# A change to a kernel

A Trainium2 kernel in raw Bass. Each change is traced through the code before it is run; then its result is given, and at the end why.

## The inputs

From the reference program:

~~~python
kernel_name = 'mk_conv_seq_d2_conv_nchw128_4f1c5e'
~~~

The reference program's inputs, by name, type and shape:

~~~text
x: float32 [4, 128, 64, 64]
L0_conv_norm_w: float32 [128]
L0_conv_norm_b: float32 [128]
L0_conv_qkv_w: float32 [384, 128]
L0_conv_qkv_b: float32 [384]
L0_conv_proj_w: float32 [128, 128]
L0_conv_proj_b: float32 [128]
L1_conv_w1: float32 [128, 128, 3, 3]
L1_conv_g1: float32 [128]
L1_conv_b1: float32 [128]
L1_conv_w_off: float32 [18, 128, 3, 3]
L1_conv_b_off: float32 [18]
L1_conv_w2: float32 [128, 128, 3, 3]
L1_conv_g2: float32 [128]
L1_conv_b2: float32 [128]
~~~

## The kernel

This version passes the check below. Parts that the changes do not touch are left out, as marked.

~~~python
import math
import concourse.bass as bass
from concourse import mybir
from contextlib import ExitStack
F32 = mybir.dt.float32
F16 = mybir.dt.float16
I32 = mybir.dt.int32
ALU = mybir.AluOpType
ACT = mybir.ActivationFunctionType
AX = mybir.AxisListType
B, C, HH, WW = 4, 128, 64, 64
N = HH * WW
NG_SIZE = C // 32
EPS = 1e-5
NCH = N // 512
# ... lines 16 to 19 left out
KT = CH // 128
# ... lines 21 to 25 left out
TAPS = 9
NOFF = 2 * TAPS
OPEN = 64
TW = 4
GROUPS = B * N // 128
GPI = N // 128
HALF = 16
NHALF = GROUPS // HALF
WR = TW + 2 + 2 * 2
WC = 12
KW = WR * WC
REACH = 2.0
SY = 2 * 6 + 1
SX = 2 * 5 + 1
PASSES = SY * SX
SLOTS = WW // TW + 2
PITCH = TW * SLOTS
GUARD = 64
IMG_ROWS = HH + 2
ROWS = 448
ZREP = ROWS * PITCH * 2 * C // (128 * 768)
NBUF = 4
# ... lines 48 to 55 left out
W_ALL = W_2 + TAPS * C
H_2 = 3 * C
H_ALL = H_2 + TAPS * C
Q_STEP = {0: 1, 2: 2, 3: 3}
K_ID, K_GRP, K_JR = 0, 128, 256
# ... lines 61 to 76 stand in the diff
    with ctx:
        def sem(name):
            return ctx.enter_context(nc.semaphore(name))
        def sb_in(scope, name, shape, dt):
            return scope.enter_context(nc.sbuf_tensor(name, shape, dt))
        WF = sb_in(ctx, "weights_f32", [128, W_ALL], F32)
        WH = sb_in(ctx, "weights_hi", [128, H_ALL], F16)
        WL = sb_in(ctx, "weights_lo", [128, H_ALL], F16)
# ... lines 85 to 91 stand in the diff
        l0 = ExitStack()
        XIN = sb_in(l0, "x_image", [128, N], F32)
        HNh = sb_in(l0, "h_hi", [128, N], F16)
        HNl = sb_in(l0, "h_lo", [128, N], F16)
        Qh = sb_in(l0, "q_hi", [128, 2, N], F16)
# ... lines 97 to 101 left out
        P = sb_in(l0, "probs", [128, CPT, CH], F32)
# ... lines 103 to 115 left out
        ST6 = sb_in(l0, "gn_stats", [128, NCH, 6], F32)
        l0.close()
        l1 = ExitStack()
        Y = sb_in(l1, "y1_then_z", [128, B, N], F32)
        OFF = sb_in(l1, "offsets", [128, B * 32, NOFF], F32)
# ... lines 121 to 135 stand in the diff
        VH = sb_in(l1e, "conv1_in_hi", [128, 4, HH + 2, WW // 2], F16)
        VL = sb_in(l1e, "conv1_in_lo", [128, 4, HH + 2, WW // 2], F16)
# ... lines 138 to 148 stand in the diff
        SOh = sb_in(l1b, "sampled_hi", [128, 2, TAPS, 128], F16)
        SOl = sb_in(l1b, "sampled_lo", [128, 2, TAPS, 128], F16)
        l1b.close()
        l1c = ExitStack()
# ... lines 153 to 155 left out
        PS = ctx.enter_context(nc.psum_tensor("psum", [128, 8, 512], F32))
        s_w = sem("weights_loaded")
        s_wb = sem("conv_weights_loaded")
        s_wc = sem("conv_weights_split")
        s_xq = [sem(f"first_image_loaded{i}") for i in range(4)]
        s_k = sem("constants_loaded")
        s_kl = sem("late_constants_loaded")
        s_zf = sem("zero_rows_stored")
        s_open = sem("opened")
        s_set = sem("setup_steps")
        s_wh = sem("weights_hi_ready")
        s_ws = sem("weights_ready")
        s_bp = sem("bias_product")
        s_pz = sem("pool_cleared")
        s_x = sem("image_loaded")
        s_tr = [sem(f"probs_dma_transposed{i}") for i in range(CPT)]
        s_xr = [sem(f"residual_loaded{i}") for i in range(2)]
        s_xo = [sem(f"x1_stored{i}") for i in range(2)]
# ... lines 174 to 179 stand in the diff
            gn="gn_steps", gs="gn_stats_ready", gp="gn_product", rs="gn_rstd", h32="h_affine", hh="h_hi_ready", hl="h_lo_ready",
            qkv="qkv_product", evh="qkv_hi_ready", evl="qkv_lo_ready",
            S="scores", mx="chunk_max", nb="exp_bias_ready", exp="chunk_exp", nm="row_max", al="factor_ready", ph="probs_hi_ready", pl="probs_lo_ready",
            T="probs_transposed", hi="probsT_hi_ready", lo="probsT_lo_ready",
            av="values", oc="values_added", rc="sum_inverse_ready", on="attn_rows_ready", ft="attn_transposed", x1="x1_ready",
            wg="conv1_w_steps", vf="conv1_in_ready", chi="conv1_in_hi_ready", clo="conv1_in_lo_ready", cv="conv1", m1="conv1_copied",
            eo="conv1_pair_ready", ye="y1_ready", bs="y1_stats",
            hA="h1_ready", hp="h1_split", of="offset_conv", oe="offset_rows_ready", ot="offset_transposed",
            ocp="offset_copied", xt="h1_transposed", xth="h1T_hi_ready", xe="h1T_ready",
# ... lines 189 to 200 stand in the diff
            return nc.Fori(start, end, engines=[eng.engine], hint_back_edge=True)
        block = ctx.enter_context(nc.Block())
        @block.sync
        def _(sp):
# ... lines 205 to 207 left out
            sp.dma_start(CN[:, :], consts[:, 0:K_LO]).then_inc(s_k, 16)
# ... lines 209 to 238 left out
            with sp.Fori(0, B) as b:
                for rb in range(NCH):
                    after(sp, "vf", b * NCH + (rb - 3))
                    rows = x1_dram[b, :, 512 * rb:512 * rb + 512].rearrange("c (r w) -> c r w", w=WW)
                    sp.dma_start(XC[:, rb % 4, :, 1:WW + 1], rows).then_inc(s_xc[rb % 4], 16)
                    if rb < 7:
# ... lines 245 to 247 left out
                        sp.dma_start(zeros[:, zs, :], ZT[:, None, :].to_broadcast([128, ZREP // 28, 768])).then_inc(s_zf, 16)
            sp.dma_start(CL[:, :], consts[:, K_LO:K_ALL]).then_inc(s_kl, 16)
            sp.wait_ge(s_zf, 16 * 28)
            for b in range(B):
                for rb in range(NCH):
                    after(sp, "xe", b * NCH + (rb + 1))
                    for r in range(TW):
# ... lines 255 to 279 stand in the diff
                sp.dma_start(FX[:, i, :], x1_dram[i // 4, :, 1024 * (i % 4):1024 * (i % 4) + 1024]).then_inc(s_fx[i // 4], 16)
            for i in range(4 * B):
                after(sp, "fa", i + 1)
                sp.dma_start(out[i // 4, :, 1024 * (i % 4):1024 * (i % 4) + 1024], FX[:, i, :]).then_inc(s_fo, 16)
            sp.wait_ge(s_fo, 4 * B * 16)
        @block.gpsimd
        def _(po):
            for k in s:
                po.sem_inc(s[k], OPEN)
            for k in s_xo + s_xs + s_tr:
                po.sem_inc(k, OPEN)
            po.sem_inc(s_open, 1)
# ... lines 292 to 299 left out
            for c in range(NCH):
                xc = XIN[:, 512 * c:512 * c + 512]
                po.tensor_scalar(xc, xc, SM[:, 16:17], SM[:, 18:19], ALU.mult, ALU.add).then_inc(s["h32"], 1)
            po.wait_ge(s_wb, 16)
            woff = WF[:, W_OFF:W_1].rearrange("p (k o) -> p k o", k=TAPS)
            po.tensor_scalar(OW[:, 0, :, 0:NOFF], woff, 1.0, None, ALU.mult).then_inc(s_wc, 1)
            po.tensor_scalar(WH[:, H_2:H_ALL], WF[:, W_2:W_ALL], 1.0, None, ALU.mult).then_inc(s_wc, 1)
# ... lines 307 to 348 left out
            po.memset(XC[:, :, :, WW + 1:WW + 2], 0.0).then_inc(s_pz, 1)
            for t in (VH, VL):
                po.memset(t[:, :, 0, :], 0.0)
                po.memset(t[:, :, HH + 1, :], 0.0).then_inc(s_pz, 1)
            po.memset(ZT[:, :], 0.0).then_inc(s_pz, 1)
            po.wait_ge(s_pz, 5)
            def conv1_in(b, rb):
# ... lines 356 to 362 left out
                po.tensor_tensor(VF[:, rb % 4, 3, :, :], ends[1][:, 1], ends[1][:, 0], ALU.subtract).then_inc(s["vf"], 1)
# ... lines 364 to 366 left out
            for t in (PDh, PDl):
                po.memset(t[:, 0, :], 0.0)
                po.memset(t[:, HH + 1, :], 0.0)
                po.memset(t[:, 1:HH + 1, 0:1], 0.0)
# ... lines 371 to 381 stand in the diff
                    po.tensor_tensor(HX[:, hb, :, :, :],
                                     CN[:, K_JR:K_JC].rearrange("p (k j) -> p k j", k=TAPS)[:, None, :, :].to_broadcast([128, HALF, TAPS, WR]),
                                     OFF[:, bass.ds(q0, HALF), 0:TAPS][:, :, :, None].to_broadcast([128, HALF, TAPS, WR]),
                                     ALU.subtract).then_inc(s["hd"], 1)
                else:
                    po.tensor_tensor(HY[:, hb, :, :, :],
                                     CN[:, K_JC:K_LO].rearrange("p (k j) -> p k j", k=TAPS)[:, None, :, :].to_broadcast([128, HALF, TAPS, WC]),
                                     OFF[:, bass.ds(q0, HALF), TAPS:NOFF][:, :, :, None].to_broadcast([128, HALF, TAPS, WC]),
                                     ALU.subtract).then_inc(s["hd"], 1)
            def interp(q, hb, g):
                after(po, "tt", q * 3 - 3)
                for a in range(WC // TW):
                    last = po.tensor_tensor(SS[:, g % 2, :, WR * TW * a:WR * TW * a + WR * TW].rearrange("p k (j x) -> p k j x", j=WR),
# ... lines 395 to 415 stand in the diff
        def _(act):
            act.wait_ge(s_open, 1)
            act.wait_ge(s_set, 2)
            act.activation(WH[:, 0:H_2], WF[:, 0:H_2], ACT.Copy).then_inc(s_wh, 1)
            def unit(b, t, par, j, scores, late2, late4, final, phase):
                U = b * CPI + t * CPT + j
                T_ = b * QT + t
                if final and j == 0:
                    after(act, "rc", T_ - 1)
                    after(act, "ft", T_ - 2)
                    act.activation(ON[:, :], ACC[:, par, 0:128], ACT.Copy, scale=RC[:, par, :]).then_inc(s["on"], 1)
# ... lines 427 to 430 left out
                if late2:
# ... lines 432 to 434 left out
                    act.activation(PTh[k][:, :, :].rearrange("p m q -> p (m q)"), PS[:, 4 + j % 2, 0:CH - 128 * DT[k]],
                                   ACT.Copy).then_inc(s["hi"], 1)
                if scores:
# ... lines 438 to 441 left out
                    act.activation(P[:, j, :], sc, ACT.Exp, bias=NB[:, par, j:j + 1]).then_inc(s["exp"], 1)
# ... lines 443 to 454 left out
            def qkv_hi(b, c, kind, bank):
# ... lines 456 to 459 left out
                else:
                    dst = (Qh, Kh)[kind][:, b % 2, 512 * c:512 * c + 512]
                    bias = SM[:, 2:3] if kind == 0 else vec(V_BK)
# ... lines 463 to 479 left out
            def conv1_copy(m, rb):
                after(act, "cv", m + 1)
                after(act, "eo", 2 * m - 2)
                act.activation(S1[:, rb % 2, :], PS[:, 2 * (rb % 4) + 1, 0:256], ACT.Copy).then_inc(s["m1"], 1)
# ... lines 484 to 495 left out
            def h1_staged(m, par):
                after(act, "xt", m + 1)
                act.wait_ge(s_xs[par], (m - par) * 32 + OPEN)
                src = PS[:, 4 + par, :].rearrange("p (t c) -> p t c", c=C)
                act.activation(XS[:, par, :, 0:C], src, ACT.Copy).then_inc(s["xth"], 1)
            def offset_rows(m, par):
                after(act, "of", m + 1)
                after(act, "ot", m - 1)
                for y in range(2):
                    band = slice(256 * y, 256 * y + 256)
                    dst = OE[:, par, band].rearrange("p (t r x) -> p t r x", r=TW, x=TW)
                    src = PS[:, par, band].rearrange("p (r t x) -> p t r x", r=TW, x=TW)
                    last = act.activation(dst, src, ACT.Identity, bias=vec(V_BO))
                last.then_inc(s["oe"], 1)
            def offset_pixels(m, par):
# ... lines 511 to 517 stand in the diff
                        after(act, "hp", n - 3)
                        after(act, "xt", n - 3)
                        ys = Y[:, bass.ds(b, 1), 512 * rb:512 * rb + 512].rearrange("p a n -> p (a n)")
                        act.activation(HT[:, rb % 4, :], ys, ACT.Relu, scale=SM[:, 13:14], bias=SM[:, 15:16]).then_inc(s["hA"], 1)
                    if rb < NCH + 2 and (rb >= 2 or not first):
                        h1_staged(n - 2, rb % 2)
                    if rb < NCH + 3 and (rb >= 3 or not first):
# ... lines 525 to 538 stand in the diff
                    after(act, "mm", q * 3 - 3)
                src = PS[0:KW, i, 0:384].rearrange("p (k t x) -> p k t x", k=3, t=8)
                dst = STh[0:KW, g % 2, :, 3 * i:3 * i + 3, :].rearrange("p t k x -> p k t x")
                act.activation(dst, src, ACT.Copy).then_inc(s["th"], 1)
            def sampled(q, g, i):
                t0, nt = SECT[i]
                after(act, "mm", q * 3 + (i + 1))
                if i == 0:
                    after(act, "c2", q - 1)
# ... lines 548 to 578 stand in the diff
                    half_image(u * 2 + 2, 0, False, False)
# ... lines 580 to 585 stand in the diff
                act.activation(FX[:, i, :], FX[:, i, :], ACT.Relu, bias=SM[:, 25:26]).then_inc(s["fa"], 1)
        @block.vector
        def _(ve):
            step = [0]
            def link(ins):
                step[0] += 1
                ins.then_inc(s_set, 1)
                ve.wait_ge(s_set, step[0])
# ... lines 594 to 602 left out
            ve.tensor_tensor(SM[:, 3:4], PS[:, 7, 0:1], vec(V_BP), ALU.add).then_inc(s_ws, 1)
            ve.wait_ge(s_ws, 1)
            def unit(b, t, par, j, scores, late2, late4, final, phase):
                U = b * CPI + t * CPT + j
                T_ = b * QT + t
                if scores:
                    after(ve, "S", U + 1)
                    sc = PS[:, 2 * (j % 2):2 * (j % 2) + 2, :].rearrange("p a n -> p (a n)")
                    ve.tensor_reduce(NM[:, par, j:j + 1], sc, AX.X, ALU.max, negate=True).then_inc(s["mx"], 1)
# ... lines 612 to 628 left out
            def values_add(b, U, T_, par, j):
                after(ve, "av", U + 1)
                acc = ACC[:, par, 0:129]
                src = PS[:, 6 + j % 2, 0:129]
# ... lines 633 to 649 left out
            def gn_stats(b, c):
                if c % 2 == 0:
                    ve.wait_ge(s_xq[c // 2], 16)
                ins = ve.bn_stats(ST6[:, c, :], XIN[:, 512 * c:512 * c + 512])
# ... lines 654 to 764 left out
            lstep = [0]
            def l1(ins):
                lstep[0] += 1
                ins.then_inc(s["l1"], 1)
                after(ve, "l1", lstep[0])
# ... lines 770 to 773 left out
                after(ve, "l1p", sem_n)
# ... lines 775 to 782 left out
            def offset_finish(b, step):
                f0 = b * FIN
                od = OFF[:, bass.ds(b * GPI, GPI), :]
                if step == 0:
                    after(ve, "ocp", b * NCH + NCH)
                    ins = ve.tensor_tensor(od, od, low, ALU.max)
                elif step == 1:
                    after(ve, "fin", f0 + 1)
                    ins = ve.tensor_tensor(od, od, HIGH[:, :, :], ALU.min)
                else:
                    after(ve, "fin", f0 + 2)
                    ins = ve.tensor_reduce(SM[:, bass.ds(b + 48, 1)], od, AX.XY, ALU.max, apply_absolute_value=True)
                ins.then_inc(s["fin"], 1)
            def h1_split(b, rbs, first):
                for rb in rbs:
                    n = b * NCH + rb
                    if rb < NCH:
# ... lines 800 to 805 left out
                        ve.tensor_tensor(PDl[w], ht, PDh[w], ALU.subtract).then_inc(s["hp"], 1)
                    if rb >= 2 or not first:
                        after(ve, "xth", n - 1)
                        src = PS[:, 4 + rb % 2, :].rearrange("p (t c) -> p t c", c=C)
                        xs = XS[:, rb % 2, :, :]
                        ve.tensor_tensor(xs[:, :, C:2 * C], src, xs[:, :, 0:C], ALU.subtract).then_inc(s["xe"], 1)
# ... lines 812 to 815 left out
                h1_split(b, range(NCH), False)
            h1_split(B - 1, range(NCH, NCH + 2), False)
            for step in range(FIN):
                offset_finish(B - 1, step)
# ... lines 820 to 832 stand in the diff
                src = PS[0:KW, i, 0:384].rearrange("p (k t x) -> p k t x", k=3, t=8)
                hi = STh[0:KW, g % 2, :, 3 * i:3 * i + 3, :].rearrange("p t k x -> p k t x")
                lo = STl[0:KW, g % 2, :, 3 * i:3 * i + 3, :].rearrange("p t k x -> p k t x")
                ve.tensor_tensor(lo, src, hi, ALU.subtract).then_inc(s["tl"], 1)
            def sampled_lo(q, g, i):
                t0, nt = SECT[i]
                after(ve, "xh", q * 3 + (i + 1))
                src = PS[:, 3 + i, 0:144 * nt].rearrange("p (t k x) -> p t k x", t=nt, k=TAPS)
                hi = SOh[:, g % 2, :, 16 * t0:16 * (t0 + nt)].rearrange("p k (t x) -> p t k x", x=16)
                lo = SOl[:, g % 2, :, 16 * t0:16 * (t0 + nt)].rearrange("p k (t x) -> p t k x", x=16)
                ve.tensor_tensor(lo, src, hi, ALU.subtract).then_inc(s["xl"], 1)
            def z_add(q, h, g):
                after(ve, "c2", q + 1)
                band = yflat[:, bass.ds(h * (HALF * 128) + (g // 2) * 256, 256)].rearrange("p (r s t x) -> p s t r x", r=TW, s=2, t=8)
# ... lines 847 to 853 stand in the diff
                    ve.bn_stats(bs, yflat[:, bass.ds(h * (HALF * 128) + c * 512, 512)]).then_inc(s["bs"], 1)
                def half_image(h, gs, first):
                    q0 = n * GROUPS + h * HALF
                    for g in gs:
                        if g < HALF:
                            for i in range(3):
                                interp_lo(q0 + g, g, i)
                        if 3 <= g < HALF + 3:
                            z_add(q0 + (g - 3), h, g - 3)
                        elif g < 3 and not first:
                            z_add(q0 + (g - 3), h - 1, g - 3 + HALF)
                        if g <= HALF and (g or not first):
                            for i in range(3):
                                sampled_lo(q0 + (g - 1), (g + 1) % 2, i)
                        if g >= 4 and g % 4 == 3:
                            z_stats(h, g // 4 - 1)
                        elif g == 3 and not first:
                            z_stats(h - 1, 3)
# ... lines 872 to 878 stand in the diff
            assert lstep[0] == L1_AB2
            for i in range(4 * B):
                ve.wait_ge(s_fx[i // 4], 64)
                ve.scalar_tensor_tensor(FX[:, i, :], Y[:, i // 4, 1024 * (i % 4):1024 * (i % 4) + 1024], SM[:, 23:24],
                                        FX[:, i, :], ALU.mult, ALU.add).then_inc(s["fr"], 1)
        @block.tensor
        def _(pe):
# ... lines 886 to 891 left out
            pe.matmul(PS[:, 7, 0:1], WF[:, W_PROJ:W_PROJ + C], vec(V_BV), start=True, stop=True).then_inc(s_bp, 1)
            pe.matmul(PS[:, 6, 0:C], WF[:, 2 * C:3 * C], WF[:, W_PROJ:W_PROJ + C], start=True, stop=True).then_inc(s_bp, 1)
            pe.wait_ge(s_ws, 1)
            pe.wait_ge(s_k, 16)
            def scores_of(b, U, t, j):
# ... lines 897 to 899 left out
                for e in range(2):
                    ks = slice(CH * j + 512 * e, CH * j + 512 * e + 512)
                    last = three(PS[:, 2 * (j % 2) + e, :], Qh[:, p, qs], Ql[:, p, qs], Kh[:, p, ks], Kl[:, p, ks], True, True)
                last.then_inc(s["S"], 1)
            def transposes(U, j, bank):
                after(pe, "exp", U + 1)
                after(pe, "lo", U - 1)
                for m in range(DT[j], KT):
                    at = 128 * (m - DT[j])
                    last = pe.transpose(PS[:, bank, at:at + 128], P[:, j, 128 * m:128 * m + 128], ident)
                last.then_inc(s["T"], 1)
            def values(p, U, T_, j):
                after(pe, "lo", U + 1)
                after(pe, "oc", U - 1)
                for n in range(KT):
# ... lines 915 to 919 left out
                    dst = PS[:, 6 + j % 2, 0:129]
                    pe.matmul(dst, th, Vh[:, p, v, 0:129], start=n == 0, stop=False)
                    pe.matmul(dst[:, 0:128], th, Vl[:, p, v, :], start=False, stop=False)
                    last = pe.matmul(dst, tl, Vh[:, p, v, 0:129], start=False, stop=n == KT - 1)
# ... lines 924 to 961 left out
            def qkv(b, c, kind, bank):
# ... lines 963 to 965 left out
                if kind < 2:
                    w = slice(kind * C, kind * C + C)
                    last = three(PS[:, bank, :], WH[:, w], WL[:, w], HNh[:, cs], HNl[:, cs], True, True)
                else:
                    w = slice(2 * C, 3 * C)
                    for i in range(4):
                        m = slice(512 * c + 128 * i, 512 * c + 128 * i + 128)
                        last = three(PS[:, bank, 128 * i:128 * i + 128], HNh[:, m], HNl[:, m], WH[:, w], WL[:, w], True, True)
# ... lines 974 to 988 left out
            with repeat(pe, 0, B) as b:
                for rb in range(NCH):
                    after(pe, "clo", b * NCH + min(rb + 2, NCH))
                    after(pe, "ye", b * NCH + (rb - 3))
                    for v in (2, 3, 0, 1):
                        dst = PS[:, 2 * (rb % 4) + v // 2, 256 * (v % 2):256 * (v % 2) + 256]
                        for dx in range(3):
# ... lines 996 to 998 left out
                            last = three(dst, wh, wl, vh, vl, dx == 0, dx == 2)
# ... lines 1000 to 1005 left out
            def offset_image(b, rbs, first):
                for rb in rbs:
                    n = b * NCH + rb
                    if rb < NCH:
                        after(pe, "hA", n + 1)
                        after(pe, "xe", n - 1)
                        for r in range(TW):
                            src = HT[:, rb % 4, :].rearrange("p (i r) -> p r i", r=TW)[:, r, :]
                            last = pe.transpose(PS[:, 4 + rb % 2, 128 * r:128 * r + 128], src, ident)
                        last.then_inc(s["xt"], 1)
                        after(pe, "hp", b * NCH + min(rb + 2, NCH))
                        after(pe, "oe", n - 1)
                        for i in range(3 * TAPS):
                            k, term = divmod(i, 3)
                            dx, dy = divmod(k, 3)
                            win = (slice(None), slice(8 * rb + dx, 8 * rb + dx + 8), slice(dy, dy + WW))
                            g = 32 * (i % 4)
                            dst = PS[g:g + 32, rb % 2, :].rearrange("p (r w) -> p r w", w=WW)
                            last = pe.matmul(dst, OW[:, int(term == 1), k, :], (PDh, PDh, PDl)[term][win], start=i < 4,
                                             stop=i >= 3 * TAPS - 4, tile_position=(0, g))
                        last.then_inc(s["of"], 1)
                    if rb >= 2 or not first:
                        after(pe, "oe", n - 1)
                        after(pe, "ocp", n - 3)
                        for t in range(4):
                            tt = slice(128 * t, 128 * t + 128)
                            last = pe.matmul(PS[:, 2 + rb % 2, NOFF * t:NOFF * t + NOFF], OE[:, rb % 2, tt], CL[:, K_SEL - K_LO:K_ALL - K_LO], start=True, stop=True)
                        last.then_inc(s["ot"], 1)
            offset_image(0, range(NCH), True)
# ... lines 1035 to 1045 stand in the diff
                    after(pe, "tl", q * 3 + (i - 2))
                    for k in range(3):
                        last = pe.transpose(PS[0:KW, i, 128 * k:128 * k + 128], SS[:, g % 2, 3 * i + k, :], ident)
                    last.then_inc(s["tt"], 1)
            def sample(q, g, i):
# ... lines 1051 to 1054 left out
                for t in range(t0, t0 + nt):
                    xw = XW[0:KW, (g // 2) % NBUF, 8 * (g % 2) + t, :]
                    sh = STh[0:KW, g % 2, t, :, :].rearrange("p k x -> p (k x)")
                    sl = STl[0:KW, g % 2, t, :, :].rearrange("p k x -> p (k x)")
                    last = three(PS[:, 3 + i, 144 * (t - t0):144 * (t - t0) + 144], xw[:, 0:C], xw[:, C:2 * C], sh, sl, True, True)
                last.then_inc(s["mm"], 1)
            def conv2(q, g, dx):
                if dx == 0:
                    after(pe, "xl", q * 3 + 3)
                    after(pe, "z", q - 1)
                for k in range(3 * dx, 3 * dx + 3):
                    w = slice(H_2 + k * C, H_2 + k * C + C)
# ... lines 1067 to 1073 stand in the diff
                        q = hid * HALF + g
                        if g < HALF:
                            interp_transposes(q, g)
                        for i in range(3):
                            if g <= HALF and (g or not first):
                                p = (g - 1) % HALF
                                if i == 0 and p % 2 == 0:
                                    pe.wait_ge(s_ld[(p // 2) % NBUF], (hid * 2 + ((g - 1) // 8 + 1)) * 48)
                                sample(q - 1, p, i)
                            if g >= 2 or not first:
                                conv2(q - 2, g % 2, i)
                half_image(0, range(HALF), True)
# ... lines 1086 to 1091 stand in the diff
        return b * (3 * NCH) + 3 * c + kind
    return FIRST.index((c, kind)) if (c, kind) in FIRST else len(FIRST) + c - 1
def schedule(eng, unit, extra):
    def tile(b, t, par, phase):
        for j in range(CPT):
            first, past = b == 0 and phase == 0, phase is None
# ... lines 1098 to 1124 left out
def kernel(**inputs):
# ... lines 1126 to 1137 left out
    consts = np.zeros((128, K_ALL), np.float32)
# ... lines 1139 to 1143 left out
    jc = np.arange(WC)[None, None, :] - c[:, None, None] - dy[None, :, None] - 3
    consts[:, K_JR:K_JC] = jr.reshape(128, -1)
    consts[:, K_JC:K_LO] = jc.reshape(128, -1)
    q = np.arange(GPI)[None, :, None]
# ... lines 1148 to 1158 stand in the diff
    out = nc.dram_tensor("out", (B, C, HH, WW), F32, kind="ExternalOutput").ap()
    build(nc, aps["x"], aps["weights"], aps["consts"], out)
    r = run(nc, [arrays], core_ids=[0])
    return r.results[0]["out"]
~~~

## The check

Each version is built for the chip and then run in the instruction-level simulator with its race detector on. The run must end, and the outputs must be finite and agree with the reference within bounds. A version can fail by a data race, a semaphore race, a deadlock, NaN or inf, wrong values, a read of memory that it has not written, or a refusal by the build. The simulator fills memory that was never written with NaN and refuses most reads of bytes that still belong to an earlier tile.

## Change 1, to the kernel above

~~~diff
--- before.py
+++ after.py
@@ -61,16 +61,18 @@
 K_JC = K_JR + TAPS * WR
 K_LO = K_JC + TAPS * WC
 K_SH = K_LO + GPI * NOFF
-K_CA = K_SH + 2 * (PASSES + PASSES // 2)
-K_CB = K_CA + 6
-K_SEL = K_CB + 6
+K_CA = K_SH + 2 * (PASSES + 1)
+K_CB = K_CA + 3
+K_SEL = K_CB + 3
 K_ALL = K_SEL + NOFF
 GN_STEPS = 9
-L1_VAR1, L1_AB1, L1_MAX, L1_FLAG, L1_VAR2, L1_AB2 = 2, 5, 6, 9, 11, 14
+L1_VAR1, L1_AB1, L1_MAX, L1_VAR2, L1_AB2 = 2, 5, 6, 8, 11
+FLAG = 3
 FIN = 3
 def build(nc, x, weights, consts, out):
     x1_dram = nc.dram_tensor("x1_scratch", [B, C, N], F32, kind="Internal").ap()
     xt_dram = nc.dram_tensor("xt_scratch", [ROWS * PITCH, 2 * C], F16, kind="Internal").ap()
+    max_dram = nc.dram_tensor("largest_scratch", [128, 1], F32, kind="Internal").ap()
     out = out.rearrange("b c h w -> b c (h w)")
     x = x.rearrange("b c h w -> b c (h w)")
     ctx = ExitStack()
@@ -85,7 +87,7 @@
         CN = sb_in(ctx, "constants", [128, K_LO], F32)
         OW = sb_in(ctx, "offset_w", [128, 2, TAPS, 32], F16)
         SM = sb_in(ctx, "small", [128, 64], F32)
-        CNT = sb_in(ctx, "pass_counts", [1, 6], I32)
+        CNT = sb_in(ctx, "pass_counts", [1, 3], I32)
         WGh = sb_in(ctx, "conv1_w_hi", [128, 4, 3, C], F16)
         WGl = sb_in(ctx, "conv1_w_lo", [128, 4, 3, C], F16)
         ident = CN[:, K_ID:K_ID + 128]
@@ -121,15 +123,11 @@
         BS = sb_in(l1, "bn_stats", [128, B * NCH, 6], F32)
         CL = sb_in(l1, "late_constants", [128, K_ALL - K_LO], F32)
         XS = sb_in(l1, "xt_stage", [128, 2, 4, 2 * C], F16)
+        ZT = sb_in(l1, "zeros_f16", [128, 768], F16)
+        FLR = sb_in(l1, "largest_row", [1, 128], F32)
         l1a = ExitStack()
-        ZT = sb_in(l1a, "zeros_f16", [128, 768], F16)
-        HIGH = sb_in(l1a, "offset_high", [128, GPI, NOFF], F32)
         PDh = sb_in(l1a, "padded_hi", [128, HH + 2, WW + 2], F16)
         PDl = sb_in(l1a, "padded_lo", [128, HH + 2, WW + 2], F16)
-        l1d = ExitStack()
-        HT = sb_in(l1d, "h1_rows", [128, 4, 512], F32)
-        OE = sb_in(l1d, "offset_rows", [128, 2, 512], F32)
-        l1d.close()
         l1e = ExitStack()
         XC = sb_in(l1e, "x1_rows", [128, 4, 8, WW + 2], F32)
         VF = sb_in(l1e, "conv1_in", [128, 4, 4, 8, WW // 2], F32)
@@ -138,11 +136,16 @@
         S1 = sb_in(l1e, "conv1_copy", [128, 2, 256], F32)
         EO = sb_in(l1e, "conv1_pair", [128, 2, 2, 256], F32)
         l1e.close()
+        l1d = ExitStack()
+        HT = sb_in(l1d, "h1_rows", [128, 4, 512], F32)
+        OE = sb_in(l1d, "offset_rows", [128, 2, 512], F32)
+        HIGH = sb_in(l1d, "offset_high", [128, GPI, NOFF], F32)
+        XW = sb_in(l1d, "xt_windows", [128, NBUF, WW // TW, 2 * C], F16)
+        HX = sb_in(l1d, "row_hats", [128, 2, HALF, TAPS, WR], F32)
+        HY = sb_in(l1d, "col_hats", [128, 2, HALF, TAPS, WC], F32)
+        l1d.close()
         l1a.close()
         l1b = ExitStack()
-        XW = sb_in(l1b, "xt_windows", [128, NBUF, WW // TW, 2 * C], F16)
-        HX = sb_in(l1b, "row_hats", [128, 2, HALF, TAPS, WR], F32)
-        HY = sb_in(l1b, "col_hats", [128, 2, HALF, TAPS, WC], F32)
         SS = sb_in(l1b, "interp", [128, 2, TAPS, KW], F32)
         STh = sb_in(l1b, "interpT_hi", [128, 2, 8, TAPS, 16], F16)
         STl = sb_in(l1b, "interpT_lo", [128, 2, 8, TAPS, 16], F16)
@@ -174,6 +177,9 @@
         s_xc = [sem(f"rows_loaded{i}") for i in range(4)]
         s_xs = [sem(f"xt_stored{i}") for i in range(2)]
         s_ld = [sem(f"windows_loaded{i}") for i in range(NBUF)]
+        s_fs = sem("largest_stored")
+        s_go = sem("count_read")
+        s_fl = sem("largest_row_loaded")
         s_fx = [sem(f"final_loaded{i}") for i in range(B)]
         s_fo = sem("final_stored")
         names = dict(
@@ -189,12 +195,17 @@
             hd="distances", hb="distances_abs", hx="hats_ready", pr="interp_ready", fin="offset_steps", sh="pass_shift",
             tt="interp_transposed", th="interpT_hi_ready", tl="interpT_lo_ready", mm="sampled",
             xh="sampled_hi_ready", xl="sampled_lo_ready", c2="conv2", z="z_added", dsh="shift_steps",
-            l1="bn_steps", l1p="bn_rstd", fl="flag_product", fz="z_cleared", fr="final_sum", fa="final_relu")
+            l1="bn_steps", l1p="bn_rstd", fg="flag_steps", fz="z_cleared", fr="final_sum", fa="final_relu")
         s = {k: sem(v) for k, v in names.items()}
         def after(eng, key, count):
             eng.wait_ge(s[key], count + OPEN)
         def stored(eng, slot_sem, n):
             eng.wait_ge(slot_sem, n * 16 + OPEN)
+        def count_passes(eng, n, regs):
+            after(eng, "fg", n * FLAG + FLAG)
+            eng.sem_inc(s_go, 1)
+            for r, (col, most) in regs:
+                eng.reg_mov(r, eng.value_load(CNT[0:1, col:col + 1], min_val=1, max_val=most))
         def vec(i):
             return WF[:, i:i + 1]
         def repeat(eng, start, end):
@@ -255,25 +266,42 @@
                         slot = (b * IMG_ROWS + (GUARD + 8 * rb)) * PITCH + (1 + r * SLOTS)
                         dst = bass.AP(xt_dram.tensor, slot * (2 * C), [[PITCH * 2 * C, 8], [2 * C, WW // TW], [1, 2 * C]])
                         sp.dma_start(dst, XS[:, rb % 2, r, :]).then_inc(s_xs[rb % 2], 16)
-            for i in range(2):
-                stored(sp, s_xs[i], B * NCH * 2)
-            after(sp, "l1", L1_FLAG)
-            ny = sp.value_load(CNT[0:1, 2:3], min_val=1, max_val=SY)
-            nx = sp.value_load(CNT[0:1, 3:4], min_val=1, max_val=SX)
-            sy0 = sp.value_load(CNT[0:1, 4:5], min_val=0, max_val=SY // 2)
-            sx0 = sp.value_load(CNT[0:1, 5:6], min_val=0, max_val=SX // 2)
+            ry, rx = sp.alloc_register("passes_y"), sp.alloc_register("passes_x")
+            sp.reg_mov(ry, 1)
+            sp.reg_mov(rx, 1)
+            with sp.Fori(0, ry) as iy_:
+                iy = sp.snap(iy_, min_val=0, max_val=SY - 1)
+                with sp.Fori(0, rx) as ix_:
+                    ix = sp.snap(ix_, min_val=0, max_val=SX - 1)
+                    sy = sp.snap((iy + SY // 2) % SY, min_val=0, max_val=SY - 1)
+                    sx = sp.snap((ix + SX // 2) % SX, min_val=0, max_val=SX - 1)
+                    def windows(b, i):
+                        after(sp, "mm", (iy * SX + ix) * (3 * GROUPS) + b * (3 * GPI) + 6 * (i - (NBUF - 1)))
+                        row = sy * WR + b * IMG_ROWS + (GUARD + TW * i - 3 - WR * (SY // 2))
+                        slot = row * PITCH + sx * (WC // TW) + (0 - (WC // TW) * (SX // 2))
+                        for a in range(WC // TW):
+                            src = bass.AP(xt_dram.tensor, (slot + a) * (2 * C),
+                                          [[PITCH * 2 * C, WR], [SLOTS * 2 * C, TW], [1, WW // TW * 2 * C]])
+                            sp.dma_start(XW[WR * TW * a:WR * TW * a + WR * TW, i % NBUF, :, :], src).then_inc(s_ld[i % NBUF], 16)
+                    def image_windows(b, last):
+                        for i in range(2):
+                            stored(sp, s_xs[i], b * (NCH * 2) + NCH * 2)
+                            sp.sem_inc(s_go, 1)
+                        for i in range(HH // TW):
+                            if i == HH // TW - 1 and not last:
+                                stored(sp, s_xs[0], b * (NCH * 2) + (NCH * 2 + TW))
+                                sp.sem_inc(s_go, 1)
+                            windows(b, i)
+                    with sp.Fori(0, B - 1) as b:
+                        image_windows(b, False)
+                    n = iy * SX + ix
+                    after(sp, "l1", L1_MAX)
+                    sp.dma_start(max_dram, SM[:, 28:29]).then_inc(s_fs, 16)
+                    sp.wait_ge(s_fs, n * 16 + 16)
+                    sp.dma_start(FLR[:, :], max_dram.rearrange("p a -> a p")).then_inc(s_fl, 16)
+                    image_windows(B - 1, True)
+                    count_passes(sp, n, ((ry, (1, SY)), (rx, (2, SX))))
             npass = sp.value_load(CNT[0:1, 0:1], min_val=1, max_val=PASSES)
-            with sp.Fori(0, ny) as iy:
-                with sp.Fori(0, nx) as ix:
-                    with sp.Fori(0, B) as b:
-                        for i in range(HH // TW):
-                            after(sp, "mm", (iy * SX + ix) * (3 * GROUPS) + b * (3 * GPI) + 6 * (i - (NBUF - 1)))
-                            row = (iy + sy0) * WR + b * IMG_ROWS + (GUARD + TW * i - 3 - WR * (SY // 2))
-                            slot = row * PITCH + (ix + sx0) * (WC // TW) + (0 - (WC // TW) * (SX // 2))
-                            for a in range(WC // TW):
-                                src = bass.AP(xt_dram.tensor, (slot + a) * (2 * C),
-                                              [[PITCH * 2 * C, WR], [SLOTS * 2 * C, TW], [1, WW // TW * 2 * C]])
-                                sp.dma_start(XW[WR * TW * a:WR * TW * a + WR * TW, i % NBUF, :, :], src).then_inc(s_ld[i % NBUF], 16)
             for i in range(4 * B):
                 if i == 0:
                     after(sp, "z", npass * GROUPS)
@@ -371,11 +399,26 @@
                 po.memset(t[:, 1:HH + 1, WW + 1:WW + 2], 0.0).then_inc(s_pz, 1)
             after(po, "l1", L1_VAR1)
             po.tensor_tensor(SM[:, 12:13], SM[:, 11:12], SM[:, 0:1], ALU.pow).then_inc(s["l1p"], 1)
+            def first_distances(k):
+                if k == 0:
+                    after(po, "fin", 2)
+                    after(po, "cv", B * NCH)
+                gs = slice(4 * (k % 4), 4 * (k % 4) + 4)
+                if k < 4:
+                    j = CN[:, K_JR:K_JC].rearrange("p (k j) -> p k j", k=TAPS)[:, None, :, :].to_broadcast([128, 4, TAPS, WR])
+                    d = OFF[:, gs, 0:TAPS][:, :, :, None].to_broadcast([128, 4, TAPS, WR])
+                    ins = po.tensor_tensor(HX[:, 0, gs, :, :], j, d, ALU.subtract)
+                else:
+                    j = CN[:, K_JC:K_LO].rearrange("p (k j) -> p k j", k=TAPS)[:, None, :, :].to_broadcast([128, 4, TAPS, WC])
+                    d = OFF[:, gs, TAPS:NOFF][:, :, :, None].to_broadcast([128, 4, TAPS, WC])
+                    ins = po.tensor_tensor(HY[:, 0, gs, :, :], j, d, ALU.subtract)
+                if k % 4 == 3:
+                    ins.then_inc(s["hd"], 1)
             for m in range(B * NCH):
                 after(po, "hA", m + 1)
                 po.memset(Y[:, m // NCH, 512 * (m % NCH):512 * (m % NCH) + 512], 0.0).then_inc(s["fz"], 1)
-            after(po, "l1", L1_FLAG)
-            npass = po.value_load(CNT[0:1, 0:1], min_val=1, max_val=PASSES)
+                if m in range(2 * NCH, 3 * NCH):
+                    first_distances(m - 2 * NCH)
             def distances(hid, q0, hb, which):
                 if which == 0:
                     after(po, "pr", hid * HALF - HALF)
@@ -395,21 +438,27 @@
                                             HX[:, hb, g, :, :, None].to_broadcast([128, TAPS, WR, TW]),
                                             HY[:, hb, g, :, None, TW * a:TW * a + TW].to_broadcast([128, TAPS, WR, TW]), ALU.mult)
                 last.then_inc(s["pr"], 1)
-            with po.Fori(0, npass) as n:
-                def half_image(h, hb, last):
+            after(po, "of", B * NCH)
+            after(po, "ot", B * NCH)
+            after(po, "xt", B * NCH)
+            passes = po.alloc_register("passes")
+            po.reg_mov(passes, 1)
+            with po.Fori(0, passes) as n:
+                def half_image(h, hb, image):
                     hid = n * NHALF + h
                     after(po, "hx", hid * 2 + 2)
                     for g in range(HALF):
                         interp(hid * HALF + g, hb, g)
-                        if not last and g in (5, 8):
-                            distances(hid + 1, (h + 1) * HALF, 1 - hb, int(g == 8))
-                for w in range(2):
-                    distances(n * NHALF, 0, 0, w)
+                        if g == 5 and image is not None:
+                            after(po, "fin", image * FIN + 2)
+                        if g in (5, 8):
+                            distances(hid + 1, (h + 1) * HALF if image is not None else 0, 1 - hb, int(g == 8))
                 with repeat(po, 0, NHALF // 2 - 1) as u:
-                    half_image(u * 2, 0, False)
-                    half_image(u * 2 + 1, 1, False)
-                half_image(NHALF - 2, 0, False)
-                half_image(NHALF - 1, 1, True)
+                    half_image(u * 2, 0, u)
+                    half_image(u * 2 + 1, 1, u + 1)
+                half_image(NHALF - 2, 0, B - 1)
+                half_image(NHALF - 1, 1, None)
+                count_passes(po, n, ((passes, (0, PASSES)),))
             after(po, "l1", L1_VAR2)
             po.tensor_tensor(SM[:, 22:23], SM[:, 21:22], SM[:, 0:1], ALU.pow).then_inc(s["l1p"], 1)
         @block.scalar
@@ -511,7 +560,21 @@
                 after(act, "ot", m + 1)
                 src = PS[:, 2 + par, 0:4 * NOFF].rearrange("p (t k) -> p t k", t=4)
                 act.activation(OFF[:, bass.ds(m * 4, 4), :], src, ACT.Copy).then_inc(s["ocp"], 1)
-            def offset_image(b, rbs, first):
+            def hats(hid, hb, step):
+                shift = SM[:, 32 + step % 2:33 + step % 2]
+                dst = (HX, HY)[step % 2][:, hb, :, :, :]
+                if step < 2:
+                    after(act, "hd", hid * 2 + (step + 1))
+                    act.activation(dst, dst, ACT.Abs, bias=shift).then_inc(s["hb"], 1)
+                else:
+                    after(act, "hb", hid * 2 + (step - 1))
+                    act.activation(dst, dst, ACT.Relu, scale=-1.0, bias=1.0).then_inc(s["hx"], 1)
+            def shift_of(n):
+                act.activation(SM[:, 32:34], CL[:, bass.ds(n * 2 + (K_SH - K_LO), 2)], ACT.Copy).then_inc(s["sh"], 1)
+                after(act, "sh", n + 1)
+            act.wait_ge(s_kl, 16)
+            shift_of(0)
+            def offset_image(b, rbs, first, hoist=False):
                 for rb in rbs:
                     n = b * NCH + rb
                     if rb < NCH:
@@ -525,14 +588,13 @@
                         offset_rows(n - 3, (rb + 1) % 2)
                     if rb >= 4 or not first:
                         offset_pixels(n - 4, rb % 2)
+                    if hoist and rb in (1, 3, 5, 7):
+                        hats(0, 0, rb // 2)
             offset_image(0, range(NCH), True)
-            with repeat(act, 1, B) as b:
+            with repeat(act, 1, B - 1) as b:
                 offset_image(b, range(NCH), False)
+            offset_image(B - 1, range(NCH), False, True)
             offset_image(B - 1, range(NCH, NCH + 4), False)
-            after(act, "l1", L1_FLAG)
-            after(act, "xe", B * NCH)
-            npass = act.value_load(CNT[0:1, 0:1], min_val=1, max_val=PASSES)
-            first_pass = act.value_load(CNT[0:1, 1:2], min_val=0, max_val=PASSES // 2)
             def interp_hi(q, g, i):
                 after(act, "tt", q * 3 + (i + 1))
                 if i == 0:
@@ -548,31 +610,23 @@
                 src = PS[:, 3 + i, 0:144 * nt].rearrange("p (t k x) -> p t k x", t=nt, k=TAPS)
                 dst = SOh[:, g % 2, :, 16 * t0:16 * (t0 + nt)].rearrange("p k (t x) -> p t k x", x=16)
                 act.activation(dst, src, ACT.Copy).then_inc(s["xh"], 1)
-            with act.Fori(0, npass) as n:
-                def hats(hid, hb, step):
-                    shift = SM[:, 32 + step % 2:33 + step % 2]
-                    dst = (HX, HY)[step % 2][:, hb, :, :, :]
-                    if step < 2:
-                        after(act, "hd", hid * 2 + (step + 1))
-                        act.activation(dst, dst, ACT.Abs, bias=shift).then_inc(s["hb"], 1)
-                    else:
-                        after(act, "hb", hid * 2 + (step - 1))
-                        act.activation(dst, dst, ACT.Relu, scale=-1.0, bias=1.0).then_inc(s["hx"], 1)
+            passes = act.alloc_register("passes")
+            act.reg_mov(passes, 1)
+            with act.Fori(0, passes) as n_:
+                n = act.snap(n_, min_val=0, max_val=PASSES - 1)
                 def half_image(h, hb, first, last):
                     hid = n * NHALF + h
                     for g in range(HALF):
                         q = hid * HALF + g
                         for i in range(3):
                             interp_hi(q, g, i)
-                        if not last and g in (10, 11, 12, 13):
+                        if last and g == 9:
+                            shift_of(n + 1)
+                        if g in (10, 11, 12, 13):
                             hats(hid + 1, 1 - hb, g - 10)
                         if g or not first:
                             for i in range(3):
                                 sampled(q - 1, (g + 1) % 2, i)
-                act.activation(SM[:, 32:34], CL[:, bass.ds((n + first_pass) * 2 + (K_SH - K_LO), 2)], ACT.Copy).then_inc(s["sh"], 1)
-                after(act, "sh", n + 1)
-                for step in range(4):
-                    hats(n * NHALF, 0, step)
                 half_image(0, 0, True, False)
                 with repeat(act, 0, NHALF // 2 - 1) as u:
                     half_image(u * 2 + 1, 1, False, False)
@@ -580,6 +634,7 @@
                 half_image(NHALF - 1, 1, False, True)
                 for i in range(3):
                     sampled(n * GROUPS + (GROUPS - 1), 1, i)
+                count_passes(act, n, ((passes, (0, PASSES)),))
             after(act, "l1", L1_AB2)
             for i in range(4 * B):
                 after(act, "fr", i + 1)
@@ -820,13 +875,9 @@
             after(ve, "fin", B * FIN)
             l1(ve.tensor_reduce(SM[:, 28:29], SM[:, 48:48 + B], AX.X, ALU.max))
             assert lstep[0] == L1_MAX
-            after(ve, "fl", 1)
-            l1(ve.tensor_reduce(SM[0:1, 29:30], PS[0:1, 6, 0:128], AX.X, ALU.max))
-            l1(ve.tensor_scalar(SM[0:1, 30:31], SM[0:1, 29:30], REACH, None, ALU.is_gt))
-            l1(ve.scalar_tensor_tensor(CNT[0:1, :], CL[0:1, K_CA - K_LO:K_CB - K_LO], SM[0:1, 30:31], CL[0:1, K_CB - K_LO:K_SEL - K_LO], ALU.mult, ALU.add))
-            assert lstep[0] == L1_FLAG
             after(ve, "fz", B * NCH)
-            npass = ve.value_load(CNT[0:1, 0:1], min_val=1, max_val=PASSES)
+            passes = ve.alloc_register("passes")
+            ve.reg_mov(passes, 1)
             yflat = Y[:, :, :].rearrange("p b n -> p (b n)")
             def interp_lo(q, g, i):
                 after(ve, "th", q * 3 + (i + 1))
@@ -847,7 +898,18 @@
                 yz = band[:, g % 2, :, :, :]
                 src = PS[:, 6 + g % 2, 0:128].rearrange("p (t r x) -> p t r x", t=8, r=TW)
                 ve.tensor_tensor(yz, src, yz, ALU.add).then_inc(s["z"], 1)
-            with ve.Fori(0, npass) as n:
+            with ve.Fori(0, passes) as n:
+                def flag(step):
+                    if step == 0:
+                        ve.wait_ge(s_fl, n * 16 + 16)
+                        ins = ve.tensor_reduce(SM[0:1, 29:30], FLR[:, :], AX.X, ALU.max)
+                    elif step == 1:
+                        ins = ve.tensor_scalar(SM[0:1, 30:31], SM[0:1, 29:30], REACH, None, ALU.is_gt)
+                    else:
+                        ins = ve.scalar_tensor_tensor(CNT[0:1, :], CL[0:1, K_CA - K_LO:K_CB - K_LO], SM[0:1, 30:31],
+                                                      CL[0:1, K_CB - K_LO:K_SEL - K_LO], ALU.mult, ALU.add)
+                    ins.then_inc(s["fg"], 1)
+                    after(ve, "fg", n * FLAG + (step + 1))
                 def z_stats(h, c):
                     after(ve, "z", n * GROUPS + h * HALF + (4 * c + 4))
                     bs = BS[:, bass.ds(h * 4 + c, 1), :].rearrange("p a n -> p (a n)")
@@ -872,7 +934,11 @@
                 half_image(0, range(HALF), True)
                 with repeat(ve, 1, NHALF) as h:
                     half_image(h, range(HALF), False)
+                for step in range(FLAG):
+                    flag(step)
                 half_image(NHALF - 1, range(HALF, HALF + 4), False)
+                count_passes(ve, n, ((passes, (0, PASSES)),))
+            npass = ve.value_load(CNT[0:1, 0:1], min_val=1, max_val=PASSES)
             after(ve, "bs", (npass + 1) * (B * NCH))
             ve.tensor_copy(SM[:, 41:42], BS[:, B * NCH - 1, 1:2])
             norm(L1_VAR2, 20, vec(V_G2), vec(V_B2), 2)
@@ -1035,11 +1101,6 @@
             with repeat(pe, 1, B) as b:
                 offset_image(b, range(NCH), False)
             offset_image(B - 1, range(NCH, NCH + 2), False)
-            after(pe, "l1", L1_MAX)
-            pe.transpose(PS[0:1, 6, 0:128], SM[:, 28:29], ident).then_inc(s["fl"], 1)
-            after(pe, "l1", L1_FLAG)
-            after(pe, "xe", B * NCH)
-            npass = pe.value_load(CNT[0:1, 0:1], min_val=1, max_val=PASSES)
             def interp_transposes(q, g):
                 after(pe, "pr", q + 1)
                 for i in range(3):
@@ -1067,7 +1128,10 @@
                     last = three(PS[:, 6 + g % 2, 0:128], WH[:, w], WL[:, w], SOh[:, g % 2, k, :], SOl[:, g % 2, k, :], k == 0, k == TAPS - 1)
                 if dx == 2:
                     last.then_inc(s["c2"], 1)
-            with pe.Fori(0, npass) as n:
+            after(pe, "xe", B * NCH)
+            passes = pe.alloc_register("passes")
+            pe.reg_mov(passes, 1)
+            with pe.Fori(0, passes) as n:
                 def half_image(h, gs, first):
                     hid = n * NHALF + h
                     for g in gs:
@@ -1086,6 +1150,7 @@
                 with repeat(pe, 1, NHALF) as h:
                     half_image(h, range(HALF), False)
                 half_image(NHALF - 1, range(HALF, HALF + 2), False)
+                count_passes(pe, n, ((passes, (0, PASSES)),))
 FIRST = [(0, 1), (0, 2), (0, 0)] + [(c, kind) for c in range(1, NCH) for kind in (1, 2)] + [(NCH - 1, 0)]
 def order(b, c, kind):
     if b:
@@ -1148,11 +1213,11 @@
     row = TW * (q // 2) + r[:, None, None] + dx[None, None, :] - 1
     col = 32 * (q % 2) + (TW * t + c)[:, None, None] + dy[None, None, :] - 1
     consts[:, K_LO:K_SH] = -1.0 - np.concatenate([row, col], axis=2).reshape(128, -1)
-    shifts = [(WR * (i - SY // 2), WC * (j - SX // 2)) for i in range(SY) for j in range(SX)]
+    shifts = [(WR * ((i + SY // 2) % SY - SY // 2), WC * ((j + SX // 2) % SX - SX // 2)) for i in range(SY) for j in range(SX)]
     consts[:, K_SH:K_SH + 2 * PASSES] = np.array(shifts).reshape(1, -1)
-    consts[:, K_CA:K_CB] = (PASSES - 1, -(PASSES // 2), SY - 1, SX - 1, -(SY // 2), -(SX // 2))
+    consts[:, K_CA:K_CB] = (PASSES - 1, SY - 1, SX - 1)
     consts[:, K_SEL:K_ALL] = p[:, None] % 32 == np.arange(NOFF)[None, :]
-    consts[:, K_CB:K_SEL] = (1, PASSES // 2, 1, 1, SY // 2, SX // 2)
+    consts[:, K_CB:K_SEL] = (1, 1, 1)
     arrays = {"x": np.ascontiguousarray(a["x"]), "weights": np.ascontiguousarray(weights), "consts": consts}
     nc = bacc.Bacc("TRN2", target_bir_lowering=False, num_devices=1)
     aps = {k: nc.dram_tensor(k, v.shape, F32, kind="ExternalInput").ap() for k, v in arrays.items()}
~~~

### Trace

1. Diff, in order.
   - Constants: the shift table shrinks to 2*(PASSES+1), CNT to 3 columns, and `L1_FLAG` becomes `FLAG = 3`. `max_dram` is added.
   - SBUF: ZT moves to l1 and FLR is new there. HIGH, XW, HX and HY move into l1d, which overlays l1e.
   - Semaphores: s_fs, s_go, s_fl and "fg" are new. "fl" goes.
   - SP: windows start with pass 0, one image at a time. The maximum goes through DRAM. The loop limits are registers.
   - Pool: `first_distances`, waits on of/ot/xt, and distances for the following pass.
   - Act: `hats` and `shift_of` are hoisted into the offset phase. The waits on L1_FLAG and xe go.
   - Vector: `flag` runs inside the pass.
   - PE: the bank 6 transpose and the L1_MAX and L1_FLAG waits go. The xe wait stays.
   - Host: the shifts rotate so that pass 0 has shift zero.

2. Space. In l1, Y 65536 + OFF 9216 + BS 768 + CL 3552 + XS 4096 + ZT 1536 + FLR 512 = 85216. PDh and PDl add 17424. l1d is HT 8192 + OE 4096 + HIGH 2304 + XW 32768 + HX 11520 + HY 13824 = 72704. The sum is 175344 bytes. The old sum was about 169784, so growth is about 5.4 KiB. W_ALL rests on W_2, which is left out, so no full total can be formed; the visible permanent tensors give no sign of an overflow.

3. Does l1b damage live l1d data? SS 8640, STh and STl 4608 each, SOh and SOl 4608 each make 27072 bytes. That covers PDh/PDl, HT (17424 to 25616) and the start of OE, and stops before HIGH and XW. Pool writes SS only after `after(po, "of", B * NCH)`, "ot" and "xt", which cover the PE reads of PD, OE and HT. "of" follows "hp", so Vector's HT reads are covered. Act and Vector write the other tensors behind "tt", "th" and "mm", which follow "pr". This overlay closes.

4. Do HX, HY and XW hit l1e data in use? `first_distances(0)` waits for fin 2 and cv 32. fin 2 follows the offsets of image 0, which follow hA and hence the statistics of all of y1. The conv1 readers are finished. XW loads follow all 32 xe waits on SP, so they are later still. HIGH's writer is left out and supports no claim.

5. Hoisted distances and hats. At m=16..19 Pool fills HX[0] and raises hd to 1; at m=20..23 it fills HY[0] and raises it to 2. Act runs hats at rb=1,3,5,7 of image 3, when hA 24 has already been issued, so no cycle forms. `shift_of(0)` raises sh to 1 before them. In the last half, `shift_of(n+1)` comes after the earlier hats, whose hb counts were waited for. At n=142 it reads entry 143, within the 144 allocated. Distances for image k wait for fin 3k+2, which covers both clamps.

6. Windows. At iy=ix=0, sy=6 and sx=5, so row = 60+66b+64+4i-3-60, the centre. Window i=15 reads relative rows 57..66, and row 66 is row 0 of the next image; its four stores are in the +TW wait. Are intermediate s_xs values safe? Act reuses XS only after (m-par)*32 on that semaphore, so batches of four DMAs do not overlap on one parity. The Trainium skill page on DMA warns about shared semaphores in flight; here the waits fall on batch boundaries.

7. Counts. SP waits for L1_MAX, stores SM[:,28], waits for s_fs at 16n+16, then loads FLR. Vector waits for s_fl, runs three steps and raises fg to 3n+3. Every engine reads CNT after that. The next pass's CNT write is behind pass work from all of them. s_go has no waiter. This protocol closes.

8. PSUM handover into the pass, where PE waits were removed. `interp_transposes(0, 0)` writes banks 0, 1 and 2. The old L1_FLAG wait implied fin 12 and thus ocp 32. What orders bank 2 now?
   - PE at n=32 writes pixels m=30 to bank 2 (`2 + rb % 2`, rb=8), after ocp 29.
   - PE at n=33 writes m=31 to bank 3, after oe 32 and ocp 30.
   - Act at n=33: staged(31), rows(30), pixels(29), giving ocp 30. At n=34: rows(31) gives oe 32, then pixels(30) reads bank 2 and gives ocp 31. At n=35: pixels(31) gives ocp 32.
   So PE's last ocp knowledge is 30, one short of the bank 2 reader.

9. Does another wait supply ocp 31?
   - `after(pe, "xe", B * NCH)`: xe 32 needs xth 32, raised by staged(31) at n=33, before pixels(30).
   - oe 32 comes from the Act instructions immediately before pixels(30).
   - `after(pe, "pr", 1)`: Pool needed hx 2, raised by Act at n=31, plus of, ot and xt, which PE raises. ot 32 only implies ocp 30. Pool waits for fin at g=5, after pr 1, and only fin 2.
   - `after(pe, "tl", q * 3 + (i - 2))` at q=0, i=2 asks for count 0, met by OPEN.
   - XW readiness gates `sample`, issued after these first transposes.
   None carries ocp 31. PE's write of PS[0:KW, 2, 0:384] and Act's read of PS[:, 2, 0:72] are unordered and share bytes.

10. Neighbours. Banks 0 and 1 are covered by oe 32. Bank 3 is first written by `sample`, which is behind th/tl work that Act issues after ocp 32, in a strict FIFO. A middle q finds its own tl count at q*3+i-2, so the gap belongs to the first i=2 only. The Trainium skill page on PSUM asks for semaphore guarding by bank and quadrant, and bank 2 lacks it here. Time separation through Pool's multiplication may hide a collision but makes no ordering.

11. Weighing: values are expected to be right in the likely timing, and no cycle was found. The missing edge exists on every schedule, in pass 0, so the race detector is expected to report Act's read of bank 2 against PE's transpose. The left-out lines and the register-limited loops leave some doubt.

Verdict before the run: it fails with a data race (chance of passing: 14 in 100).

### Result

The version failed with a data race.

~~~text
PsumBankConflict: PSUM bank conflict (core 0): PE WRITE(psum) and the earlier Activation READ(psum) both use PSUM bank 2, partitions 0-31, and nothing orders them: the earlier instruction is Activation instruction #2149 and engine PE is only synchronized with Activation instructions through #2148.
Prior Instruction I-10415 : ACT Activation wait:S[offset_transposed]>=95 out=[dt.float32@offsets_set+2160:[[2304, 128], [1, 72]]] in=[dt.float32@psum_set+1024:[[4096, 128], [1, 72]], 0, 1, 0] func=ActivationFunctionType.Copy  update:S[offset_copied]++1
Current Instruction I-32314 :  PE Matmult wait:S[interpT_lo_ready]>=R[PE_tmp_32311] out=[dt.float32@psum_set+1024:[[4096, 120], [1, 128]]] in=[dt.float32@constants_set:[[454, 128], [1, 128]], dt.float32@interp_set+720:[[2160, 128], [1, 120]]] start_tensor_calc=True stop_tensor_calc=True is_transpose=True tile_size=(128, 128) tile_position=(0, 0) 
~~~

## Trying a fix

Steps 8 and 9 found this fault. The wait `offset_transposed`>=95 is OPEN 64 plus 31, so the Activation read is m=30 in PSUM bank 2. The PE transpose, at offset 1024, is i=2, whose `interpT_lo_ready` wait does not order it. A wait for `ocp` at 32 supplies the edge.

~~~diff
--- before.py
+++ after.py
@@ -1130,4 +1130,5 @@
                     last.then_inc(s["c2"], 1)
             after(pe, "xe", B * NCH)
+            after(pe, "ocp", B * NCH)
             passes = pe.alloc_register("passes")
             pe.reg_mov(passes, 1)
~~~

PE waits for `ocp` 32 before its pass loop, which orders both last pixel copies before banks 2 and 3 are reused. Act reaches that count from `ot` 32, already issued by PE, so no cycle forms. No space or semaphore total changes. The first run stopped at the start of pass 0, so the register-limited loops, the DRAM maximum and the final FX overlay could still hide a second fault. Passing is more likely than not. Chance of passing: 72 in 100.

The patched version passed the check.

The pass bears out the missing `ocp` edge and shows that the doubts over register-limited loops and the FX overlay hid no fault for this check. FX's placement itself stands in left-out lines. The patch cures the fault. It orders more than the fault needs, since the first transposes into banks 0 and 1 now also wait for the last two pixel copies. The same wait placed just before the i=2 transposes would order bank 2 and leave those two banks free of it; that was not run. The patched version was not run on a chip.

## Why change 1 failed

The deciding rule is to guard PSUM by bank and quadrant, and it stands in the Trainium skill page on PSUM. Before the change, `after(pe, "l1", L1_FLAG)` protected these lines: it followed all the `fin` steps, and through them `after(ve, "ocp", b * NCH + NCH)` of the last image. On a chip an overlap would raise `PSUM_COLLISION`, and an early write would destroy offsets. Pool's work before `pr` 1 probably separates the two in time, which was not run.

The trace in hindsight. The verdict before the run was right, and by the true cause. Steps 8 and 9 decided it, and they hold. The totals recount: 85216 + 17424 + 72704 = 175344, against 169784 before.

Step 10 on bank 3 leans on `sample`, whose waits are left out. Printed lines close it anyway: PE passes tl 1 to 3 in `interp_transposes(1, 1)` before `sample(0, 0, 0)`, and tl 1 follows th 1, which Act raises after ocp 32. Step 2 could form no full total. The patched version's pass settles the doubt about space for the check.

To carry over. When a wait on a late combined result is removed so that a phase can start early, list each PSUM bank at the new phase's first access to it, and find a remaining wait, or add one, that covers the completion of the last read or write of that bank by another engine. A count from the instruction issued just before that access does not cover it.
